# A change to a kernel

A Trainium2 kernel in Tile for eight cores. Each change is traced through the code before it is run; then its result is given, and at the end why.

## The inputs

From the reference program:

~~~python
kernel_name = 'mk_seq_postln_d1_jaxref_r4_f0de2a'
~~~

The reference program's inputs, by name, type and shape, before any split over the cores:

~~~text
L0_attn_x: bfloat16 [4, 1024, 256]
L0_attn_time_decay: bfloat16 [256]
L0_attn_time_mix_k: bfloat16 [256]
L0_attn_time_mix_v: bfloat16 [256]
L0_attn_time_mix_r: bfloat16 [256]
L0_attn_time_mix_g: bfloat16 [256]
L0_attn_W_r: bfloat16 [256, 256]
L0_attn_W_k: bfloat16 [256, 256]
L0_attn_W_v: bfloat16 [256, 256]
L0_attn_W_g: bfloat16 [256, 256]
L0_attn_W_o: bfloat16 [256, 256]
L0_attn_ln_gamma: bfloat16 [256]
L0_attn_ln_beta: bfloat16 [256]
L0_ffn_w_gate: bfloat16 [704, 256]
L0_ffn_w_up: bfloat16 [704, 256]
L0_ffn_w_down: bfloat16 [256, 704]
~~~

## The kernel

This version passes the check below. Lines that stand in the diff are not repeated here, as marked.

~~~python
# ... lines 1 to 4 stand in the diff
F32 = mybir.dt.float32
BF = mybir.dt.bfloat16
I16 = mybir.dt.int16
I32 = mybir.dt.int32
OP = mybir.AluOpType
ACT = mybir.ActivationFunctionType
AX = mybir.AxisListType
def input_shard_spec():
    allm = ("core_a", "core_b", "hbm")
    return {
        "L0_attn_x": (("core_a", "core_b"), None, None),
        "L0_ffn_w_gate": (allm, None),
        "L0_ffn_w_up": (allm, None),
        "L0_ffn_w_down": (allm, None),
    }
# ... lines 20 to 181 stand in the diff
            t = psum(BF)
# ... lines 183 to 219 stand in the diff
                in1=Dk[:], op=OP.mult)
# ... lines 221 to 280 stand in the diff
            s64 = wp.tile([128, nb], F32, name=name + "s")
            nc.vector.tensor_scalar(out=s64[:], in0=am[:], scalar1=64.0 / 6.0, scalar2=64e-12, op0=OP.mult, op1=OP.max)
# ... lines 283 to 289 stand in the diff
            nc.vector.tensor_scalar(out=M[:].bitcast(I16), in0=xs[:].bitcast(I16), scalar1=0x7F80, scalar2=0x0040, op0=OP.bitwise_and, op1=OP.bitwise_or)
            nc.vector.tensor_scalar(out=M[:], in0=M[:], scalar1=64.0, scalar2=1.5, op0=OP.mult, op1=OP.max)
            nc.vector.tensor_tensor(out=xs[:], in0=M[:], in1=xs[:], op=OP.add)
            nc.vector.tensor_tensor(out=xs[:], in0=xs[:], in1=M[:], op=OP.subtract)
            q = wp.tile([128, 16, nb], BF, name=name + "q")
            nc.vector.tensor_tensor(out=q[:], in0=xs[:], in1=sb[:].unsqueeze(1).broadcast_to([128, 16, nb]), op=OP.mult)
            return q
        nhalf = cp.tile([128, 1], F32, name="nhalf")
        nc.vector.memset(nhalf[:], -0.5)
        def stats(src, name):
            st = wp.tile([128, 6], F32, name=name + "st")
# ... lines 301 to 369 stand in the diff
            hv = hh[:].rearrange("p e b -> p b e")
            for nh in range(2):
                pg, pu = psum(), psum()
                for gu, t in ((0, pg), (1, pu)):
                    for ch in range(2):
                        k = (gu * 2 + ch) * 88
                        nc.tensor.matmul(t[:, 0:352], xqT[:, ch, :], wg[:, nh * 4:nh * 4 + 4, k:k + 88], start=(ch == 0), stop=(ch == 1))
                sg = wp.tile([128, 352], BF, name="sg")
# ... lines 378 to 402 stand in the diff
                inc = cc.remote_dma_broadcast_einops(og[:], ob[:], remote_sem=recv, repeat="R p f -> S p R f")
# ... lines 404 to 406 stand in the diff
~~~

## The check

Each version is built for the chip and then run in the instruction-level simulator with its race detector on. The run must end, and the outputs must be finite and agree with the reference within bounds. A version can fail by a data race, a semaphore race, a deadlock, NaN or inf, wrong values, a read of memory that it has not written, or a refusal by the build. The simulator fills memory that was never written with NaN and refuses most reads of bytes that still belong to an earlier tile. Tile gives a tile its slot at its first write; tiles of one tag take their slots in the order in which the code first writes them, while other ready work may be reordered; a deadlock over slots is found when the kernel is built. The race detector takes semaphore waits and drains, with what follows from them, as order. Queue order serves between TensorE's matmuls and transposes, except in the row-tile case below; on another engine it does not order a compute instruction's write after an earlier compute instruction's read, whatever the distance. It also counts as data races, when nothing orders them, two engines on one PSUM bank and 32-partition quadrant, reads included; two matmuls from different row tiles of one tiling mode into one bank and quadrant; and two Pool instructions in which different Q7 cores both read or both write the same 16 partitions, the cores being counted from each operand's start partition. A wait on an engine's compute instruction covers its earlier compute instructions. Most reads of SBUF or PSUM bytes last written under another tensor's name are refused, padding included.

## Change 1, to the kernel above

~~~diff
--- before.py
+++ after.py
@@ -1,4 +1,5 @@
 import numpy as np
+import ml_dtypes
 import concourse.bass as bass
 import concourse.tile as tile
 from concourse import mybir
@@ -20,162 +21,103 @@
 def _consts():
     p = np.arange(128)
     s = p % 64
-    cols = []
     ca = [16 * a + 7.5 for a in range(4)]
-    cols += [np.where(s // 16 <= a, -(ca[a] - s), 0.0) for a in range(4)]
+    cols = [np.where(s // 16 <= a, -(ca[a] - s), 0.0) for a in range(4)]
     cols += [np.where(s // 16 <= a, 0.0, -1.0e4) for a in range(4)]
-    cols += [np.where(s // 16 == a, -(s - ca[a]), 0.0) for a in range(4)]
-    cols += [np.where(s // 16 == a, 0.0, -1.0e4) for a in range(4)]
-    cols += [-(s + 8.5)]
     cols += [-(503.5 - (128 * m + p)) for m in range(4)]
-    cols += [(p // 16 == h) * 1.0 for h in range(8)]
+    cols += [(s // 16 == j) * 1.0 for j in range(4)]
     cols += [((p % 32) // 16 == c // 16) * 1.0 for c in range(32)]
-    cols += [(t >= s) * 1.0 for t in range(64)]
-    return np.ascontiguousarray(np.stack(cols, 1).astype(np.float32))
+    cols += [np.full(128, t - (16 * (t // 16) + 7.5)) for t in range(64)]
+    cols += [np.full(128, t + 8.5) for t in range(64)]
+    f = np.ascontiguousarray(np.stack(cols, 1).astype(np.float32))
+    eye = np.eye(128)
+    b = [eye] + [eye * (s // 16 == a)[:, None] for a in range(4)]
+    b += [(np.arange(64)[None, :] >= s[:, None]) * 1.0]
+    return f, np.ascontiguousarray(np.concatenate(b, 1).astype(ml_dtypes.bfloat16))
 def kernel(tc, ins, outs):
     nc = tc.nc
     x = ins["L0_attn_x"]
     out = outs[0]
-    cst_d = nc.inline_tensor(_consts(), name="cst_tab")
-    flag_np = np.zeros((2, 128), np.float32)
-    flag_np[0, :] = -1.0e5
+    cf, cb = _consts()
+    cst_d = nc.inline_tensor(cf, name="cst_tab")
+    cstb_d = nc.inline_tensor(cb, name="cstb_tab")
+    flag_np = np.zeros((2, 128, 3), np.float32)
+    flag_np[0, :] = [-1.0e5, 1.0, 0.0]
+    flag_np[1, :] = [0.0, 0.0, 1.0]
     flag_d = nc.inline_tensor(flag_np, name="flag_tab")
-    idn_d = nc.inline_tensor(np.eye(128, dtype=np.float32), name="idn_tab")
-    NCST = 29 + 32 + 64
+    NF, NBT = cf.shape[1], cb.shape[1]
     pid = nc.sync.partition_id()
     half = pid % 2
     with (
         tc.tile_pool(name="cst", bufs=1) as cp,
-        tc.tile_pool(name="wk", bufs=2) as wp,
+        tc.tile_pool(name="wk", bufs=3) as wp,
         tc.tile_pool(name="ps", bufs=8, space=bass.MemoryType.PSUM) as pp,
         nc.allow_low_precision("bf16 matmul operands"),
     ):
         def psum(dt=F32, name="ps"):
             return pp.tile([128, 512 if dt == F32 else 1024], dt, tag="ps", name=name)
-        xo = cp.tile([128, 4, 256], BF, name="xo")
-        nc.sync.dma_start(out=xo[:], in_=x[0, bass.ds(half * 512, 512), :].rearrange("(m p) c -> p m c", p=128))
-        xpf = cp.tile([128, 4, 256], BF, name="xpf")
-        nc.scalar.dma_start(out=xpf[:], in_=x[0, 0:512, :].rearrange("(m p) c -> p m c", p=128))
-        wsrc = ["L0_attn_W_k", "L0_attn_W_v", "L0_attn_W_r", "L0_attn_W_g", "L0_attn_W_o"]
-        wn = cp.tile([128, 5, 2, 256], BF, name="wn")
-        for i, n in enumerate(wsrc):
-            eng = [nc.scalar, nc.sync][i % 2]
-            eng.dma_start(out=wn[:, i, :, :], in_=ins[n][:, :].rearrange("(o p) c -> p o c", p=128))
-        idf = cp.tile([128, 128], F32, name="idf")
-        nc.gpsimd.dma_start(out=idf[:], in_=idn_d[:])
-        cst = cp.tile([128, NCST], F32, name="cst")
-        nc.gpsimd.dma_start(out=cst[:], in_=cst_d[:])
-        wt = cp.tile([128, 3, 176], BF, name="wt")
-        for i, n in enumerate(["L0_ffn_w_gate", "L0_ffn_w_up", "L0_ffn_w_down"]):
-            nc.gpsimd.dma_start(out=wt[:, i, :], in_=ins[n][:, :].flatten().rearrange("(p f) -> p f", p=128))
-        mixc = cp.tile([128, 4, 2], BF, name="mixc")
-        with nc.allow_non_contiguous_dma("small vectors"):
-            for i, n in enumerate(["k", "v", "r", "g"]):
-                nc.gpsimd.dma_start(out=mixc[:, i, :], in_=ins["L0_attn_time_mix_" + n][:].rearrange("(h p) -> p h", p=128))
-            xprev = cp.tile([128, 2, 2], BF, name="xprev")
-            nc.sync.dma_start(out=xprev[:, 0, :], in_=x[0, bass.ds(half * 510 + 1, 1), :].rearrange("o (h p) -> p (o h)", p=128))
-            nc.sync.dma_start(out=xprev[:, 1, :], in_=x[0, 1:2, :].rearrange("o (h p) -> p (o h)", p=128))
-            flag = cp.tile([128, 1], F32, name="flag")
-            nc.sync.dma_start(out=flag[:], in_=flag_d[bass.ds(half, 1), :].rearrange("o p -> p o"))
         td = ins["L0_attn_time_decay"]
         eb = cp.tile([128, 256], BF, name="eb")
         nc.scalar.dma_start(out=eb[:], in_=td[:].unsqueeze(0).broadcast_to([128, 256]))
-        tdp = cp.tile([128, 2, 32], BF, name="tdp")
-        for q in range(4):
-            src = td[:].rearrange("(h q c) -> q h c", h=2, q=4)[q].unsqueeze(0).broadcast_to([32, 2, 32])
-            nc.scalar.dma_start(out=tdp[32 * q:32 * q + 32, :, :], in_=src)
+        cstb = cp.tile([128, NBT], BF, name="cstb")
+        nc.scalar.dma_start(out=cstb[:], in_=cstb_d[:])
+        wn = cp.tile([128, 5, 2, 256], BF, name="wn")
+        def wload(eng, i, n):
+            eng.dma_start(out=wn[:, i, :, :], in_=ins["L0_attn_W_" + n][:, :].rearrange("(o p) c -> p o c", p=128))
+        wload(nc.scalar, 0, "k")
+        xpf = cp.tile([128, 4, 256], BF, name="xpf")
+        nc.sync.dma_start(out=xpf[:], in_=x[0, 0:512, :].rearrange("(m p) c -> p m c", p=128))
+        wload(nc.sync, 1, "v")
+        xo = cp.tile([128, 4, 256], BF, name="xo")
+        nc.sync.dma_start(out=xo[:], in_=x[0, bass.ds(half * 512, 512), :].rearrange("(m p) c -> p m c", p=128))
+        flag = cp.tile([128, 3], F32, name="flag")
+        nc.sync.dma_start(out=flag[:], in_=flag_d[bass.ds(half, 1), :, :].rearrange("o p k -> (o p) k"))
+        wload(nc.sync, 2, "r")
+        wload(nc.sync, 3, "g")
+        wload(nc.sync, 4, "o")
+        cst = cp.tile([128, NF], F32, name="cst")
+        nc.gpsimd.dma_start(out=cst[:], in_=cst_d[:])
+        mixc = cp.tile([128, 5, 2], BF, name="mixc")
+        with nc.allow_non_contiguous_dma("small vectors"):
+            for i, n in enumerate(["mix_k", "mix_v", "mix_r", "mix_g", "decay"]):
+                nc.gpsimd.dma_start(out=mixc[:, i, :], in_=ins["L0_attn_time_" + n][:].rearrange("(h p) -> p h", p=128))
+        wt = cp.tile([128, 688], BF, name="wt")
+        nc.vector.memset(wt[64:128, 0:512], 0.0)
+        nc.gpsimd.dma_start(out=wt[0:88, 0:256], in_=ins["L0_ffn_w_gate"][:, :])
+        nc.gpsimd.dma_start(out=wt[0:88, 256:512], in_=ins["L0_ffn_w_up"][:, :])
+        nc.gpsimd.dma_start(out=wt[:, 512:688], in_=ins["L0_ffn_w_down"][:, :].rearrange("r (q f) -> (r q) f", q=4))
         gam = cp.tile([128, 256], BF, name="gam")
-        nc.scalar.dma_start(out=gam[:], in_=ins["L0_attn_ln_gamma"][:].unsqueeze(0).broadcast_to([128, 256]))
+        nc.gpsimd.dma_start(out=gam[:], in_=ins["L0_attn_ln_gamma"][:].unsqueeze(0).broadcast_to([128, 256]))
         bet = cp.tile([128, 256], BF, name="bet")
-        nc.scalar.dma_start(out=bet[:], in_=ins["L0_attn_ln_beta"][:].unsqueeze(0).broadcast_to([128, 256]))
-        idb = cp.tile([128, 128], BF, name="idb")
-        nc.vector.tensor_copy(idb[:], idf[:])
-        cmask = cp.tile([128, 64], BF, name="cmask")
-        nc.vector.tensor_copy(cmask[:], cst[:, 61:125])
-        mixf = cp.tile([128, 4, 2], F32, name="mixf")
-        nc.vector.tensor_copy(mixf[:], mixc[:])
+        nc.gpsimd.dma_start(out=bet[:], in_=ins["L0_attn_ln_beta"][:].unsqueeze(0).broadcast_to([128, 256]))
+        idb = cstb[:, 0:128]
+        cmask = cstb[:, 640:704]
+        warm = cp.tile([128, 1], F32, name="warm")
+        nc.vector.memset(warm[:], 0.0)
+        warm2 = cp.tile([128, 1], F32, name="warm2")
+        nc.scalar.activation(out=warm2[:], in_=warm[:], func=ACT.Exp)
+        Sx = cp.tile([128, 2, 8, 4, 32], BF, name="Sx")
+        nc.vector.memset(Sx[:], 0.0)
+        scd = cp.tile([128, 64, 8], F32, name="scd")
+        nc.vector.memset(scd[:], 0.0)
+        mixf = cp.tile([128, 2, 4, 2], F32, name="mixf")
+        nc.vector.tensor_copy(mixf[:, 1], mixc[:, 0:4])
+        nc.vector.tensor_scalar(out=mixf[:, 0], in0=mixc[:, 0:4], scalar1=-1.0, scalar2=1.0, op0=OP.mult, op1=OP.add)
         ee = cp.tile([128, 256], F32, name="ee")
         nc.scalar.activation(out=ee[:], in_=eb[:], func=ACT.Exp)
         nc.vector.tensor_scalar(out=ee[:], in0=ee[:], scalar1=10.0, scalar2=None, op0=OP.min)
-        eep = cp.tile([128, 2, 32], F32, name="eep")
-        nc.scalar.activation(out=eep[:], in_=tdp[:], func=ACT.Exp)
-        nc.vector.tensor_scalar(out=eep[:], in0=eep[:], scalar1=10.0, scalar2=None, op0=OP.min)
         Dk = cp.tile([128, 2, 4, 128], BF, name="Dk")
-        Dp = cp.tile([128, 2, 5, 128], BF, name="Dp")
-        Dx = cp.tile([128, 4, 256], BF, name="Dx")
         ee2 = ee[:].rearrange("p (h c) -> p h c", h=2)
         for a in range(4):
             nc.scalar.activation(out=Dk[:, :, a, :], in_=ee2, func=ACT.Exp, scale=cst[:, a:a + 1], bias=cst[:, 4 + a:5 + a])
-        for m in range(4):
-            nc.scalar.activation(out=Dx[:, m, :], in_=ee[:], func=ACT.Exp, scale=cst[:, 17 + m:18 + m], bias=flag[:])
-        for a in range(4):
-            nc.scalar.activation(out=Dp[:, :, a, :], in_=ee2, func=ACT.Exp, scale=cst[:, 8 + a:9 + a], bias=cst[:, 12 + a:13 + a])
-        nc.scalar.activation(out=Dp[:, :, 4, :], in_=ee2, func=ACT.Exp, scale=cst[:, 16:17])
-        scd = cp.tile([128, 64, 8], F32, name="scd")
-        nc.vector.memset(scd[:], 0.0)
-        for b in range(1, 8):
-            nc.scalar.activation(out=scd[:, :, b], in_=eep[:].rearrange("p h c -> p (h c)"), func=ACT.Exp, scale=-64.0)
-        NB = 33
-        wtb = wt[:].rearrange("p i (b e) -> p (i b) e", e=16)
-        wam = cp.tile([128, NB], F32, name="wam")
-        nc.vector.tensor_reduce(out=wam[:], in_=wtb, axis=AX.X, op=OP.max, apply_absolute_value=True)
-        wsc = cp.tile([128, NB], F32, name="wsc")
-        nc.vector.tensor_scalar(out=wsc[:], in0=wam[:], scalar1=1.0 / 6.0, scalar2=1e-12, op0=OP.mult, op1=OP.max)
-        wri = cp.tile([128, NB], F32, name="wri")
-        nc.vector.reciprocal(out=wri[:], in_=wsc[:])
-        nc.vector.tensor_scalar(out=wri[:], in0=wri[:], scalar1=float(1.0 - 2.0 ** -22), scalar2=None, op0=OP.mult)
-        wxn = cp.tile([128, NB, 16], F32, name="wxn")
-        nc.vector.tensor_tensor(out=wxn[:], in0=wtb, in1=wri[:].unsqueeze(2).broadcast_to([128, NB, 16]), op=OP.mult)
-        wM = cp.tile([128, NB, 16], F32, name="wM")
-        wMi = wM[:].bitcast(I32)
-        nc.vector.tensor_scalar(out=wMi, in0=wxn[:].bitcast(I32), scalar1=0x7F800000, scalar2=0x00400000, op0=OP.bitwise_and, op1=OP.bitwise_or)
-        nc.vector.tensor_scalar(out=wM[:], in0=wM[:], scalar1=1.5, scalar2=None, op0=OP.max)
-        C22 = float(2.0 ** 22)
-        nc.vector.scalar_tensor_tensor(out=wxn[:], in0=wM[:], scalar=C22, in1=wxn[:], op0=OP.mult, op1=OP.add)
-        nc.vector.scalar_tensor_tensor(out=wxn[:], in0=wM[:], scalar=-C22, in1=wxn[:], op0=OP.mult, op1=OP.add)
-        wq = cp.tile([128, 3, 176], BF, name="wq")
-        nc.vector.tensor_tensor(out=wq[:].rearrange("p i (b e) -> p (i b) e", e=16), in0=wxn[:],
-                                in1=wsc[:].unsqueeze(2).broadcast_to([128, NB, 16]), op=OP.mult)
-        wscr = nc.dram_tensor("wscr", [3, 128 * 176], BF, kind="Internal")
-        nc.sync.dma_start(out=wscr[:, :].rearrange("i (p f) -> p i f", p=128), in_=wq[:])
-        wr = cp.tile([88, 2, 256], BF, name="wr")
-        nc.sync.dma_start(out=wr[:], in_=wscr[0:2, :].rearrange("i (r c) -> r i c", r=88))
-        wd = cp.tile([32, 704], BF, name="wd")
-        nc.sync.dma_start(out=wd[:], in_=wscr[2, :].rearrange("(r c) -> r c", r=32))
-        ws = cp.tile([128, 544], BF, name="ws")
-        tp = psum(BF)
-        wrp = cp.tile([88, 2, 256], BF, name="wrp")
-        for gu in range(2):
-            nc.vector.tensor_copy(wrp[:, gu, :].rearrange("r (e b) -> r e b", e=16), wr[:, gu, :].rearrange("r (b e) -> r e b", e=16))
-            for ch in range(2):
-                k = gu * 2 + ch
-                nc.tensor.transpose(tp[:, k * 88:k * 88 + 88], wrp[:, gu, ch * 128:ch * 128 + 128], idb[0:88, 0:88])
-        nc.scalar.copy(out=ws[:, 0:352], in_=tp[:, 0:352])
-        tp2 = psum(BF)
-        wdp = cp.tile([32, 704], BF, name="wdp")
-        nc.vector.tensor_copy(wdp[:].rearrange("r (e b) -> r e b", e=16), wd[:].rearrange("r (b e) -> r e b", e=16))
-        nc.vector.memset(ws[64:128, 512:544], 0.0)
-        for kt in range(6):
-            n = 128 if kt < 5 else 64
-            nc.tensor.transpose(tp2[0:n, kt * 32:kt * 32 + 32], wdp[:, kt * 128:kt * 128 + n], idb[0:32, 0:32])
-        nc.scalar.copy(out=ws[:, 352:512], in_=tp2[:, 0:160])
-        nc.scalar.copy(out=ws[0:64, 512:544], in_=tp2[0:64, 160:192])
-        wg = cp.tile([128, 8, 544], BF, name="wg")
-        with tc.collective(replica_groups=[list(range(8))], shared_outs=[wg[:]], sems=1) as cc:
-            (recv,) = cc.sems
-            inc = cc.remote_dma_broadcast_einops(wg[:], ws[:], remote_sem=recv, repeat="R p f -> S p R f")
-            cc.wait_inc(recv, inc, acquire=[wg[:]])
-        def load_xT(xt, prev_col, name):
-            xT = cp.tile([128, 2, 513], BF, name=name)
-            nc.vector.tensor_copy(xT[:, :, 0], prev_col)
+        def load_xT(xt, name):
+            xT = cp.tile([128, 2, 514], BF, name=name)
             t = psum(BF)
             for h in range(2):
                 for m in range(4):
-                    nc.tensor.transpose(t[:, (h * 4 + m) * 128:(h * 4 + m + 1) * 128], xt[:, m, h * 128:h * 128 + 128], idb[:])
+                    nc.tensor.transpose(t[:, (h * 4 + m) * 128:(h * 4 + m + 1) * 128], xt[:, m, h * 128:h * 128 + 128], idb)
             nc.vector.tensor_copy(xT[:, :, 1:513], t[:].rearrange("p (h c) -> p h c", h=2))
-            xx = cp.tile([128, 2, 512], BF, name=name + "x")
-            nc.vector.tensor_tensor(out=xx[:], in0=xT[:, :, 0:512], in1=xT[:, :, 1:513], op=OP.subtract)
-            return xT, xx
+            return xT
         WT = cp.tile([128, 2, 2, 4, 256], BF, name="WT")
         WoT = cp.tile([128, 2, 256], BF, name="WoT")
         def wtrans(i):
@@ -183,37 +125,33 @@
             for ch in range(2):
                 for oh in range(2):
                     nc.tensor.transpose(t[:, ch * 256 + oh * 128:ch * 256 + oh * 128 + 128],
-                                        wn[:, i, oh, ch * 128:ch * 128 + 128], idb[:])
+                                        wn[:, i, oh, ch * 128:ch * 128 + 128], idb)
             tv = t[:, 0:512].rearrange("p (h c) -> p h c", h=2)
             if i == 4:
                 nc.scalar.mul(out=WoT[:], in_=tv, mul=0.5)
                 return
-            nc.scalar.copy(out=WT[:, :, 0, i, :], in_=tv)
             for ch in range(2):
-                nc.vector.tensor_scalar(out=WT[:, ch, 1, i, :], in0=tv[:, ch, :], scalar1=mixf[:, i, ch:ch + 1], scalar2=None, op0=OP.mult)
-        for i in range(2):
-            wtrans(i)
-        xTp, xxp = load_xT(xpf, xprev[:, 1, :], "xTp")
-        xTo, xxo = load_xT(xo, xprev[:, 0, :], "xTo")
-        for i in range(2, 5):
-            wtrans(i)
-        def kv_proj(xT, xx, m):
+                nc.scalar.activation(out=WT[:, ch, 0, i, :], in_=tv[:, ch, :], func=ACT.Copy, scale=mixf[:, 0, i, ch:ch + 1])
+                nc.vector.tensor_scalar(out=WT[:, ch, 1, i, :], in0=tv[:, ch, :], scalar1=mixf[:, 1, i, ch:ch + 1], scalar2=None, op0=OP.mult)
+        xTp = load_xT(xpf, "xTp")
+        nc.vector.tensor_copy(xTp[:, :, 0], xTp[:, :, 2])
+        wtrans(0)
+        wtrans(1)
+        xTo = load_xT(xo, "xTo")
+        nc.vector.tensor_scalar(out=xTo[:, :, 0], in0=xTp[:, :, 2], scalar1=flag[:, 1:2], scalar2=None, op0=OP.mult)
+        nc.vector.scalar_tensor_tensor(out=xTo[:, :, 0], in0=xTp[:, :, 512], scalar=flag[:, 2:3], in1=xTo[:, :, 0], op0=OP.mult, op1=OP.add)
+        wtrans(2)
+        def kv_proj(xT, m):
             t = psum()
             for j in range(4):
                 ch, mx = j % 2, j // 2
-                l = xT[:, ch, 1 + m * 128:1 + m * 128 + 128] if mx == 0 else xx[:, ch, m * 128:m * 128 + 128]
+                l = xT[:, ch, 1 - mx + m * 128:1 - mx + m * 128 + 128]
                 nc.tensor.matmul(t[:], l, WT[:, ch, mx, 0:2, :].rearrange("p i c -> p (i c)"), start=(j == 0), stop=(j == 3))
             return t
-        vP = cp.tile([128, 4, 256], BF, name="vP")
-        kP = cp.tile([128, 4, 256], BF, name="kP")
-        for m in range(4):
-            t = kv_proj(xTp, xxp, m)
-            nc.scalar.copy(out=vP[:, m, :], in_=t[:, 256:512])
-            nc.vector.tensor_tensor(out=kP[:, m, :], in0=t[:, 0:256], in1=Dx[:, m, :], op=OP.mult)
         kO = cp.tile([128, 4, 2, 256], BF, name="kO")
         kv = cp.tile([128, 4, 2, 4, 128], BF, name="kv")
-        for m in range(4):
-            t = kv_proj(xTo, xxo, m)
+        def own_kv(m):
+            t = kv_proj(xTo, m)
             nc.scalar.copy(out=kO[:, m, :, :], in_=t[:].rearrange("p (i c) -> p i c", i=2))
             nc.vector.tensor_tensor(
                 out=kv[:, m], in0=kO[:, m, 0, :].rearrange("p (h c) -> p h c", h=2).unsqueeze(2).broadcast_to([128, 2, 4, 128]),
@@ -221,60 +159,135 @@
         rT = cp.tile([128, 2, 512], BF, name="rT")
         vT = cp.tile([128, 2, 512], BF, name="vT")
         gT = cp.tile([128, 2, 512], BF, name="gT")
-        rbd = cp.tile([128, 2, 8, 512], BF, name="rbd")
+        rz = cp.tile([128, 2, 4, 512], BF, name="rz")
         def tproj(i, oh):
             t = psum()
             for j in range(4):
                 ch, mx = j % 2, j // 2
-                r_ = xTo[:, ch, 1:513] if mx == 0 else xxo[:, ch, :]
-                nc.tensor.matmul(t[:], WT[:, ch, mx, i, oh * 128:oh * 128 + 128], r_, start=(j == 0), stop=(j == 3))
+                nc.tensor.matmul(t[:], WT[:, ch, mx, i, oh * 128:oh * 128 + 128], xTo[:, ch, 1 - mx:513 - mx], start=(j == 0), stop=(j == 3))
             return t
+        own_kv(0)
         for oh in range(2):
             t = tproj(1, oh)
             nc.scalar.copy(out=vT[:, oh, :], in_=t[:])
             t = tproj(2, oh)
             nc.scalar.copy(out=rT[:, oh, :], in_=t[:])
-            for h in range(8):
-                nc.vector.tensor_scalar(out=rbd[:, oh, h, :], in0=rT[:, oh, :], scalar1=cst[:, 21 + h:22 + h], scalar2=None, op0=OP.mult)
+            for j in range(4):
+                nc.vector.tensor_scalar(out=rz[:, oh, j, :], in0=rT[:, oh, :], scalar1=cst[:, 12 + j:13 + j], scalar2=None, op0=OP.mult)
+        for m in range(1, 4):
+            own_kv(m)
+        Dx = cp.tile([128, 4, 256], BF, name="Dx")
+        vP = cp.tile([128, 4, 256], BF, name="vP")
+        kP = cp.tile([128, 4, 256], BF, name="kP")
+        for m in range(4):
+            nc.scalar.activation(out=Dx[:, m, :], in_=ee[:], func=ACT.Exp, scale=cst[:, 8 + m:9 + m], bias=flag[:, 0:1])
+            t = kv_proj(xTp, m)
+            nc.scalar.copy(out=vP[:, m, :], in_=t[:, 256:512])
+            nc.vector.tensor_tensor(out=kP[:, m, :], in0=t[:, 0:256], in1=Dx[:, m, :], op=OP.mult)
+        eep = cp.tile([128, 2, 32], F32, name="eep")
+        for q in range(4):
+            nc.gpsimd.tensor_copy(eep[32 * q:32 * q + 32], ee[:].rearrange("p (h q c) -> p q h c", h=2, q=4)[32 * q:32 * q + 32, q])
+        nc.scalar.activation(out=scd[:, :, 1:8], in_=eep[:].rearrange("p h c -> p (h c)").unsqueeze(2).broadcast_to([128, 64, 7]), func=ACT.Exp, scale=-64.0)
+        wtrans(3)
+        ec = cp.tile([128, 2], F32, name="ec")
+        nc.scalar.activation(out=ec[:], in_=mixc[:, 4, :], func=ACT.Exp)
+        nc.vector.tensor_scalar(out=ec[:], in0=ec[:], scalar1=10.0, scalar2=-1.0, op0=OP.min, op1=OP.mult)
+        ET = cp.tile([128, 2, 2, 64], BF, name="ET")
+        for kind in range(2):
+            for hf in range(2):
+                nc.scalar.activation(out=ET[:, kind, hf, :], in_=cst[:, 48 + 64 * kind:112 + 64 * kind], func=ACT.Exp, scale=ec[:, hf:hf + 1])
         for oh in range(2):
             t = tproj(3, oh)
             nc.scalar.activation(out=gT[:, oh, :], in_=t[:], func=ACT.Tanh, scale=0.5)
-        uE = psum()
-        uO = psum()
-        uP = psum()
+        nc.vector.tensor_scalar(out=gT[:], in0=gT[:], scalar1=1.0, scalar2=None, op0=OP.add)
+        GE = cp.tile([128, 2, 2, 512], BF, name="GE")
         for hf in range(2):
-            for pr in range(4):
-                c0 = hf * 128 + pr * 32
-                for m in range(4):
-                    nc.tensor.matmul(uP[32 * pr:32 * pr + 32, hf * 32:hf * 32 + 32], vP[:, m, c0:c0 + 32], kP[:, m, c0:c0 + 32],
-                                     start=(m == 0), stop=(m == 3), tile_position=(0, 32 * pr))
-        for c2 in range(2):
-            u = (uE, uO)[c2]
-            r0 = 64 * c2
+            for kind in range(2):
+                nc.vector.tensor_tensor(
+                    out=GE[:, kind, hf, :].rearrange("p (b t) -> p b t", t=64), in0=gT[:, hf, :].rearrange("p (b t) -> p b t", t=64),
+                    in1=ET[:, kind, hf, :].unsqueeze(1).broadcast_to([128, 8, 64]), op=OP.mult)
+        wtrans(4)
+        def states():
+            uE, uO, uP = psum(), psum(), psum()
+            for c2 in range(2):
+                u = (uE, uO)[c2]
+                r0 = 64 * c2
+                for hf in range(2):
+                    for pr in range(4):
+                        c0 = hf * 128 + pr * 32
+                        for m in range(4 - c2):
+                            col = hf * 128 + (m + c2) * 32
+                            nc.tensor.matmul(u[32 * pr:32 * pr + 32, col:col + 32], kO[r0:r0 + 64, m, 1, c0:c0 + 32],
+                                             kv[r0:r0 + 64, m, hf, 3, pr * 32:pr * 32 + 32], start=True, stop=True,
+                                             tile_position=(r0, 32 * pr))
             for hf in range(2):
                 for pr in range(4):
                     c0 = hf * 128 + pr * 32
-                    for m in range(4 - c2):
-                        col = hf * 128 + (m + c2) * 32
-                        nc.tensor.matmul(u[32 * pr:32 * pr + 32, col:col + 32], kO[r0:r0 + 64, m, 1, c0:c0 + 32],
-                                         kv[r0:r0 + 64, m, hf, 3, pr * 32:pr * 32 + 32], start=True, stop=True,
-                                         tile_position=(r0, 32 * pr))
-        sc1 = cp.tile([128, 2, 32, 8], F32, name="sc1")
-        pm = cst[:, 29:61].unsqueeze(1).broadcast_to([128, 4, 32])
-        for hf in range(2):
-            ev = sc1[:, hf].rearrange("p c (b two) -> p two b c", two=2)
-            nc.vector.tensor_tensor(out=ev[:, 1], in0=uE[:, hf * 128:hf * 128 + 128].rearrange("p (b c) -> p b c", b=4), in1=pm, op=OP.mult)
-            nc.vector.tensor_tensor(out=ev[:, 0, 1:4], in0=uO[:, hf * 128 + 32:hf * 128 + 128].rearrange("p (b c) -> p b c", b=3), in1=pm[:, 0:3], op=OP.mult)
-            nc.vector.tensor_tensor(out=ev[:, 0, 0], in0=uP[:, hf * 32:hf * 32 + 32], in1=cst[:, 29:61], op=OP.mult)
-        S = cp.tile([128, 2, 32, 8], BF, name="S")
-        nc.vector.tensor_tensor_scan(out=S[:].rearrange("p h c b -> p (h c b)"), data0=scd[:].rearrange("p c b -> p (c b)"),
-                                     data1=sc1[:].rearrange("p h c b -> p (h c b)"), initial=0.0, op0=OP.mult, op1=OP.add)
-        Sx = cp.tile([128, 2, 8, 4, 32], BF, name="Sx")
-        nc.gpsimd.memset(Sx[:], 0.0)
-        for pr in range(4):
-            sl = slice(32 * pr, 32 * pr + 32)
-            for hf in range(2):
-                nc.vector.tensor_copy(Sx[sl, hf, :, pr, :], S[sl, hf].rearrange("p c b -> p b c"))
+                    for m in range(4):
+                        nc.tensor.matmul(uP[32 * pr:32 * pr + 32, hf * 32:hf * 32 + 32], vP[:, m, c0:c0 + 32], kP[:, m, c0:c0 + 32],
+                                         start=(m == 0), stop=(m == 3), tile_position=(0, 32 * pr))
+            sc1 = cp.tile([128, 2, 32, 8], F32, name="sc1")
+            pm = cst[:, 16:48].unsqueeze(1).broadcast_to([128, 4, 32])
+            for hf in range(2):
+                ev = sc1[:, hf].rearrange("p c (b two) -> p two b c", two=2)
+                nc.vector.tensor_tensor(out=ev[:, 1], in0=uE[:, hf * 128:hf * 128 + 128].rearrange("p (b c) -> p b c", b=4), in1=pm, op=OP.mult)
+                nc.vector.tensor_tensor(out=ev[:, 0, 1:4], in0=uO[:, hf * 128 + 32:hf * 128 + 128].rearrange("p (b c) -> p b c", b=3), in1=pm[:, 0:3], op=OP.mult)
+                nc.vector.tensor_tensor(out=ev[:, 0, 0], in0=uP[:, hf * 32:hf * 32 + 32], in1=cst[:, 16:48], op=OP.mult)
+            S = cp.tile([128, 2, 32, 8], BF, name="S")
+            nc.vector.tensor_tensor_scan(out=S[:].rearrange("p h c b -> p (h c b)"), data0=scd[:].rearrange("p c b -> p (c b)"),
+                                         data1=sc1[:].rearrange("p h c b -> p (h c b)"), initial=0.0, op0=OP.mult, op1=OP.add)
+            for pr in range(4):
+                sl = slice(32 * pr, 32 * pr + 32)
+                for hf in range(2):
+                    cpy = nc.vector.tensor_copy if hf == 0 else nc.scalar.copy
+                    cpy(out=Sx[sl, hf, :, pr, :], in_=S[sl, hf].rearrange("p c b -> p b c"))
+        NB = 43
+        wg = cp.tile([128, 8, 544], BF, name="wg")
+        def weights():
+            wtb = wt[:].rearrange("p (b e) -> p b e", e=16)
+            wam = cp.tile([128, NB], F32, name="wam")
+            nc.vector.tensor_reduce(out=wam[:], in_=wtb, axis=AX.X, op=OP.max, apply_absolute_value=True)
+            wsc = cp.tile([128, NB], F32, name="wsc")
+            nc.vector.tensor_scalar(out=wsc[:], in0=wam[:], scalar1=1.0 / 6.0, scalar2=1e-12, op0=OP.mult, op1=OP.max)
+            wri = cp.tile([128, NB], F32, name="wri")
+            nc.vector.reciprocal(out=wri[:], in_=wsc[:])
+            nc.vector.tensor_scalar(out=wri[:], in0=wri[:], scalar1=float(1.0 - 2.0 ** -22), scalar2=None, op0=OP.mult)
+            wxn = cp.tile([128, NB, 16], F32, name="wxn")
+            nc.gpsimd.tensor_tensor(out=wxn[:], in0=wtb, in1=wri[:].unsqueeze(2).broadcast_to([128, NB, 16]), op=OP.mult)
+            wM = cp.tile([128, NB, 16], F32, name="wM")
+            C22 = float(2.0 ** 22)
+            nc.vector.tensor_scalar(out=wM[:].bitcast(I32), in0=wxn[:].bitcast(I32), scalar1=0x7F800000, scalar2=0x00400000, op0=OP.bitwise_and, op1=OP.bitwise_or)
+            nc.vector.tensor_scalar(out=wM[:], in0=wM[:], scalar1=1.5, scalar2=C22, op0=OP.max, op1=OP.mult)
+            nc.gpsimd.tensor_tensor(out=wxn[:], in0=wM[:], in1=wxn[:], op=OP.add)
+            nc.gpsimd.tensor_tensor(out=wxn[:], in0=wxn[:], in1=wM[:], op=OP.subtract)
+            wq = cp.tile([128, 2, 16, 16], BF, name="wq")
+            wqd = cp.tile([128, 11, 16], BF, name="wqd")
+            for gu in range(2):
+                nc.gpsimd.tensor_tensor(out=wq[0:88, gu].rearrange("p e b -> p b e"), in0=wxn[0:88, gu * 16:gu * 16 + 16],
+                                        in1=wsc[0:88, gu * 16:gu * 16 + 16].unsqueeze(2).broadcast_to([88, 16, 16]), op=OP.mult)
+            nc.gpsimd.tensor_tensor(out=wqd[:], in0=wxn[:, 32:43], in1=wsc[:, 32:43].unsqueeze(2).broadcast_to([128, 11, 16]), op=OP.mult)
+            wd = cp.tile([32, 704], BF, name="wd")
+            nc.sync.dma_start(out=wd[:].rearrange("r (q f) -> r q f", q=4), in_=wqd[:].rearrange("p b e -> p (b e)"))
+            ws = cp.tile([128, 544], BF, name="ws")
+            tp = psum(BF)
+            for gu in range(2):
+                for ch in range(2):
+                    k = gu * 2 + ch
+                    nc.tensor.transpose(tp[:, k * 88:k * 88 + 88], wq[0:88, gu].rearrange("p e b -> p (e b)")[:, ch * 128:ch * 128 + 128], idb[0:88, 0:88])
+            nc.scalar.copy(out=ws[:, 0:352], in_=tp[:, 0:352])
+            tp2 = psum(BF)
+            wdp = cp.tile([32, 704], BF, name="wdp")
+            nc.vector.tensor_copy(wdp[:].rearrange("r (e b) -> r e b", e=16), wd[:].rearrange("r (b e) -> r e b", e=16))
+            nc.vector.memset(ws[64:128, 512:544], 0.0)
+            for kt in range(6):
+                n = 128 if kt < 5 else 64
+                nc.tensor.transpose(tp2[0:n, kt * 32:kt * 32 + 32], wdp[:, kt * 128:kt * 128 + n], idb[0:32, 0:32])
+            nc.scalar.copy(out=ws[:, 352:512], in_=tp2[:, 0:160])
+            nc.scalar.copy(out=ws[0:64, 512:544], in_=tp2[0:64, 160:192])
+            with tc.collective(replica_groups=[list(range(8))], shared_outs=[wg[:]], sems=1) as cc:
+                (recv,) = cc.sems
+                inc = cc.remote_dma_broadcast_einops(wg[:], ws[:], remote_sem=recv, repeat="R p f -> S p R f")
+                cc.wait_inc(recv, inc, acquire=[wg[:]])
         def quant(src, nb, name):
             am = wp.tile([128, nb], F32, name=name + "am")
             nc.vector.tensor_reduce(out=am[:], in_=src.rearrange("p e b -> p b e"), axis=AX.X, op=OP.max, apply_absolute_value=True)
@@ -283,7 +296,7 @@
             r64 = wp.tile([128, nb], BF, name=name + "r")
             nc.vector.reciprocal(out=r64[:], in_=s64[:])
             sb = wp.tile([128, nb], BF, name=name + "sb")
-            nc.vector.tensor_copy(sb[:], s64[:])
+            nc.gpsimd.tensor_copy(sb[:], s64[:])
             xs = wp.tile([128, 16, nb], BF, name=name + "xs")
             nc.vector.tensor_tensor(out=xs[:], in0=src, in1=r64[:].unsqueeze(1).broadcast_to([128, 16, nb]), op=OP.mult)
             M = wp.tile([128, 16, nb], BF, name=name + "M")
@@ -301,69 +314,75 @@
             nc.vector.bn_stats(out=st[:], in_=src)
             mv = wp.tile([128, 2], F32, name=name + "mv")
             nc.vector.bn_aggr(out=mv[:], in_=st[:])
+            rs = wp.tile([128, 1], F32, name=name + "rs")
             ve = wp.tile([128, 1], F32, name=name + "ve")
             nc.vector.tensor_scalar(out=ve[:], in0=mv[:, 1:2], scalar1=1e-5, scalar2=None, op0=OP.add)
-            rs = wp.tile([128, 1], F32, name=name + "rs")
             nc.gpsimd.tensor_tensor(out=rs[:], in0=ve[:], in1=nhalf[:], op=OP.pow)
-            return mv, rs
-        for m in range(4):
+            nb = wp.tile([128, 1], F32, name=name + "nb")
+            nc.vector.scalar_tensor_tensor(out=nb[:], in0=mv[:, 0:1], scalar=-1.0, in1=rs[:], op0=OP.mult, op1=OP.mult)
+            return rs, nb
+        def tile_stages(m):
             pA = [psum(), psum()]
             for hf in range(2):
                 for c2 in range(2):
                     t0 = m * 128 + c2 * 64
-                    nc.tensor.matmul(pA[hf][64 * c2:64 * c2 + 64, :], vT[:, hf, t0:t0 + 64],
-                                     rbd[:, hf, :, t0:t0 + 64], start=True, stop=True, tile_position=(0, 64 * c2))
-            Am = wp.tile([128, 2, 8, 64], BF, name="Am")
-            for hf in range(2):
-                nc.scalar.copy(out=Am[:, hf], in_=pA[hf][:].rearrange("p (h t) -> p h t", h=8))
-            Am2 = wp.tile([128, 16, 64], BF, name="Am2")
-            nc.vector.tensor_tensor(out=Am2[:], in0=Am[:].rearrange("p f h t -> p (f h) t"),
-                                    in1=cmask[:].unsqueeze(1).broadcast_to([128, 16, 64]), op=OP.mult)
-            pO = [psum(), psum()]
-            for c2 in range(2):
-                rows = slice(64 * c2, 64 * c2 + 64)
-                for hf in range(2):
-                    ov = pO[hf][:].rearrange("p (a h i) -> p h a i", a=4, h=8)
-                    for h in range(8):
-                        nc.tensor.matmul(ov[rows, h], Am2[rows, hf * 8 + h, :], kv[rows, m, hf, :, h * 16:h * 16 + 16],
-                                         start=True, stop=True, tile_position=(64 * c2, 64 * c2))
-            pI = psum()
-            for c2 in range(2):
-                t0 = m * 128 + c2 * 64
-                for hf in range(2):
-                    nc.tensor.matmul(pI[64 * c2:64 * c2 + 64, hf * 128:hf * 128 + 128], rT[:, hf, t0:t0 + 64],
-                                     Sx[:, hf, 2 * m + c2].rearrange("p q c -> p (q c)"), start=True, stop=True, tile_position=(0, 64 * c2))
-            Oc = wp.tile([128, 2, 5, 128], BF, name="Oc")
-            for hf in range(2):
-                nc.scalar.copy(out=Oc[:, hf, 0:4, :], in_=pO[hf][:].rearrange("p (a c) -> p a c", a=4))
-            nc.scalar.copy(out=Oc[:, :, 4, :], in_=pI[:, 0:256].rearrange("p (h c) -> p h c", h=2))
-            Om = wp.tile([128, 2, 5, 128], BF, name="Om")
-            nc.vector.tensor_tensor(out=Om[:], in0=Oc[:], in1=Dp[:], op=OP.mult)
-            pT = psum()
-            for hf in range(2):
-                for a in range(5):
-                    nc.tensor.matmul(pT[:, hf * 128:hf * 128 + 128], Om[:, hf, a, :], idb[:], start=(a == 0), stop=(a == 4))
-            ag = wp.tile([128, 2, 128], BF, name="ag")
-            nc.vector.scalar_tensor_tensor(out=ag[:], in0=gT[:, :, m * 128:m * 128 + 128], scalar=1.0,
-                                           in1=pT[:, 0:256].rearrange("p (h c) -> p h c", h=2), op0=OP.add, op1=OP.mult)
-            pY = psum()
-            for ch in range(2):
-                nc.tensor.matmul(pY[:, 0:256], ag[:, ch, :], WoT[:, ch, :], start=(ch == 0), stop=(ch == 1))
-            mv, rs = stats(pY[:, 0:256], "l1")
+                    for g in range(2):
+                        nc.tensor.matmul(pA[g][64 * c2:64 * c2 + 64, hf * 256:hf * 256 + 256], vT[64 * g:64 * g + 64, hf, t0:t0 + 64],
+                                         rz[64 * g:64 * g + 64, hf, :, t0:t0 + 64], start=True, stop=True, tile_position=(64 * g, 64 * c2))
+            Am = wp.tile([128, 8, 64], BF, name="Am")
+            Am2 = wp.tile([128, 2, 8, 64], BF, name="Am2")
+            mk = cmask.unsqueeze(1).broadcast_to([128, 8, 64])
+            nc.scalar.copy(out=Am[:], in_=pA[1][:].rearrange("p (h t) -> p h t", h=8))
+            nc.vector.tensor_tensor(out=Am2[:, 0], in0=pA[0][:].rearrange("p (h t) -> p h t", h=8), in1=mk, op=OP.mult)
+            nc.gpsimd.tensor_tensor(out=Am2[:, 1], in0=Am[:], in1=mk, op=OP.mult)
             xb = wp.tile([128, 256], F32, name="xb")
             nc.gpsimd.tensor_tensor(out=xb[:], in0=xo[:, m, :], in1=bet[:], op=OP.add)
+            yield
+            pO = [psum(), psum()]
+            for g in range(2):
+                for c2 in range(2):
+                    rows = slice(64 * c2, 64 * c2 + 64)
+                    for hf in range(2):
+                        ov = pO[hf][:].rearrange("p (a h i) -> p h a i", a=4, h=8)
+                        for j in range(4):
+                            h = 4 * g + j
+                            nc.tensor.matmul(ov[rows, h], Am2[rows, g, hf * 4 + j, :], kv[rows, m, hf, :, h * 16:h * 16 + 16],
+                                             start=True, stop=True, tile_position=(64 * c2, 64 * c2))
+            Oc = wp.tile([128, 2, 4, 128], BF, name="Oc")
+            for hf in range(2):
+                nc.scalar.copy(out=Oc[:, hf], in_=pO[hf][:].rearrange("p (a c) -> p a c", a=4))
+            yield
+            pT = psum()
+            for hf in range(2):
+                for c2 in range(2):
+                    t0 = m * 128 + c2 * 64
+                    nc.tensor.matmul(pT[:, 256 + hf * 128 + c2 * 64:256 + hf * 128 + c2 * 64 + 64],
+                                     Sx[:, hf, 2 * m + c2].rearrange("p q c -> p (q c)"), rT[:, hf, t0:t0 + 64], start=True, stop=True)
+            for hf in range(2):
+                for a in range(4):
+                    nc.tensor.matmul(pT[:, hf * 128:hf * 128 + 128], Oc[:, hf, a, :], cstb[:, 128 + a * 128:256 + a * 128], start=(a == 0), stop=(a == 3))
+            ug = wp.tile([128, 2, 2, 128], BF, name="ug")
+            nc.vector.tensor_tensor(out=ug[:], in0=pT[:].rearrange("p (k h t) -> p k h t", k=2, h=2), in1=GE[:, :, :, m * 128:m * 128 + 128], op=OP.mult)
+            pY = psum()
+            for k in range(4):
+                nc.tensor.matmul(pY[:, 0:256], ug[:, k // 2, k % 2, :], WoT[:, k % 2, :], start=(k == 0), stop=(k == 3))
+            rs, nb = stats(pY[:, 0:256], "l1")
+            y = wp.tile([128, 256], F32, name="y")
+            nc.scalar.activation(out=y[:], in_=pY[:, 0:256], func=ACT.Identity, scale=rs[:], bias=nb[:])
             z = wp.tile([128, 256], F32, name="z")
-            nc.vector.scalar_tensor_tensor(out=z[:], in0=pY[:, 0:256], scalar=mv[:, 0:1], in1=gam[:], op0=OP.subtract, op1=OP.mult)
-            nc.vector.scalar_tensor_tensor(out=z[:], in0=z[:], scalar=rs[:], in1=xb[:], op0=OP.mult, op1=OP.add)
-            mv, rs = stats(z[:], "l2")
+            nc.gpsimd.tensor_tensor(out=z[:], in0=y[:], in1=gam[:], op=OP.mult)
+            nc.gpsimd.tensor_tensor(out=z[:], in0=z[:], in1=xb[:], op=OP.add)
+            yield
+            rs, nb = stats(z[:], "l2")
             x1 = wp.tile([128, 16, 16], BF, name="x1")
-            nc.vector.tensor_scalar(out=x1[:].rearrange("p e b -> p b e"), in0=z[:].rearrange("p (b e) -> p b e", e=16),
-                                    scalar1=mv[:, 0:1], scalar2=rs[:], op0=OP.subtract, op1=OP.mult)
+            nc.scalar.activation(out=x1[:].rearrange("p e b -> p b e"), in_=z[:].rearrange("p (b e) -> p b e", e=16),
+                                 func=ACT.Identity, scale=rs[:], bias=nb[:])
             xq = quant(x1[:], 16, "xq")
+            yield
             tq = psum(BF)
             xqf = xq[:].rearrange("p e b -> p (e b)")
             for ch in range(2):
-                nc.tensor.transpose(tq[:, ch * 128:ch * 128 + 128], xqf[:, ch * 128:ch * 128 + 128], idb[:])
+                nc.tensor.transpose(tq[:, ch * 128:ch * 128 + 128], xqf[:, ch * 128:ch * 128 + 128], idb)
             xqT = wp.tile([128, 2, 128], BF, name="xqT")
             nc.scalar.copy(out=xqT[:], in_=tq[:, 0:256].rearrange("p (h c) -> p h c", h=2))
             hh = wp.tile([128, 16, 44], BF, name="hh")
@@ -378,25 +397,26 @@
                 nc.scalar.activation(out=sg[:], in_=pg[:, 0:352], func=ACT.Silu)
                 nc.vector.tensor_tensor(out=hv[:, nh * 22:nh * 22 + 22, :], in0=pu[:, 0:352].rearrange("p (b e) -> p b e", e=16),
                                         in1=sg[:].rearrange("p (b e) -> p b e", e=16), op=OP.mult)
+            yield
             hq = quant(hh[:], 44, "hq")
+            yield
             hqf = hq[:].rearrange("p e b -> p (e b)")
             th = psum(BF)
             for kt in range(6):
                 n = 128 if kt < 5 else 64
-                nc.tensor.transpose(th[0:n, kt * 128:kt * 128 + 128], hqf[:, kt * 128:kt * 128 + n], idb[:])
+                nc.tensor.transpose(th[0:n, kt * 128:kt * 128 + 128], hqf[:, kt * 128:kt * 128 + n], idb)
             hqT = wp.tile([128, 6, 128], BF, name="hqT")
             nc.scalar.copy(out=hqT[:, 0:5], in_=th[:, 0:640].rearrange("p (k c) -> p k c", k=5))
             nc.scalar.copy(out=hqT[0:64, 5], in_=th[0:64, 640:768])
             pD = psum()
+            nc.tensor.matmul(pD[:, 0:256], idb, x1[:].rearrange("p e b -> p b e"), start=True, stop=False)
             for kt in range(6):
                 n = 128 if kt < 5 else 64
-                nc.tensor.matmul(pD[:, 0:256], hqT[0:n, kt, :], wg[0:n, :, 352 + kt * 32:384 + kt * 32], start=(kt == 0), stop=(kt == 5))
-            z2 = wp.tile([128, 256], F32, name="z2")
-            nc.vector.tensor_tensor(out=z2[:].rearrange("p (b e) -> p b e", e=16), in0=pD[:, 0:256].rearrange("p (b e) -> p b e", e=16),
-                                    in1=x1[:].rearrange("p e b -> p b e"), op=OP.add)
-            mv, rs = stats(z2[:], "l3")
+                nc.tensor.matmul(pD[:, 0:256], hqT[0:n, kt, :], wg[0:n, :, 352 + kt * 32:384 + kt * 32], start=False, stop=(kt == 5))
+            rs, nb = stats(pD[:, 0:256], "l3")
             ob = wp.tile([128, 256], BF, name="ob")
-            nc.vector.tensor_scalar(out=ob[:], in0=z2[:], scalar1=mv[:, 0:1], scalar2=rs[:], op0=OP.subtract, op1=OP.mult)
+            nc.scalar.activation(out=ob[:], in_=pD[:, 0:256], func=ACT.Identity, scale=rs[:], bias=nb[:])
+            yield
             og = wp.tile([128, 8, 256], BF, name="og")
             with tc.collective(replica_groups=[list(range(8))], shared_outs=[og[:]], sems=1) as cc:
                 (recv,) = cc.sems
@@ -404,3 +424,11 @@
                 cc.wait_inc(recv, inc, acquire=[og[:]])
             ov = out[:, :, :].rearrange("b (h m p) c -> m p (b h) c", h=2, m=4, p=128)[m]
             nc.sync.dma_start(out=ov, in_=og[:])
+            yield
+        states()
+        weights()
+        gens = [tile_stages(m) for m in range(4)]
+        for step in range(8 + 2 * 3):
+            for m in range(4):
+                if 0 <= step - 2 * m < 8:
+                    next(gens[m])
~~~

### Trace

1. Hunks, in order.
- `_consts` now returns an fp32 table `f` and a bf16 table `b`, so column numbers move.
- `flag` widens to three columns, and pool `wk` goes to `bufs=3`.
- Loads are reordered and `wt` becomes [128, 688]. `xprev`, `tdp`, `idf` and `Dp` go.
- `load_xT` loses its difference tensor, and `wtrans` scales both weight copies.
- `rbd` becomes `rz`; `ET` and `GE` are new; `eep` is copied on Pool.
- `states()` and `weights()` become functions. The DRAM scratch `wscr` becomes an SBUF-to-SBUF DMA.
- `quant` and `stats` move work to Pool, and `stats` returns `rs, nb`.
- The tile loop becomes a generator of eight stages, driven by a 14-step loop.

2. Table columns. `f` holds 4+4 (0-7), 4 (8-11), 4 (12-15), 32 (16-47), 64 (48-111) and 64 (112-175). The uses are `a`, `4 + a`, `8 + m`, `12 + j`, `16:48` and `48 + 64 * kind:112 + 64 * kind`, and all land. `b` holds 128 + 4*128 + 64 = 704 columns. `cmask = cstb[:, 640:704]` and the masked identities at `128 + a * 128` match.

3. Token shift. The old form was W*cur + mix*W*(prev-cur), that is (1-mix)W*cur + mix*W*prev. The new `mixf[:, 0]` is -mix+1 and feeds slot 0. `1 - mx` selects column 1 (cur) for mx=0 and column 0 (prev) for mx=1. These agree. Column 0 of `xTp` takes column 2, which is time 1, as the old `x[0, 1:2]` did. For `xTo`, half 0 has flags (1, 0) and takes time 1. Half 1 has (0, 1) and takes column 512, time 511, and 510+1 = 511. Column 513 is never written; the widest read is `1:513`.

4. Does the transposed decay equal the old one? Old: row t multiplied by exp(-ee(t-ca)) under its own block a, plus exp(-ee(t+8.5)) for the carried state. New: masked identity a picks rows of block a while `pT` transposes, then `GE` multiplies by (tanh+1)*ET. `ec` is -min(exp(decay), 10) per channel, from `mixc[:, 4, :]` loaded as "decay". ET kind 0 uses t-ca and kind 1 uses t+8.5. The exponent reaches at most 75, within bf16 range. `pT` columns are k*256+h*128+t, matching `GE[:, :, :, m*128:...]`. Algebra closed.

5. Accumulation in `pT`. Four single matmuls with `start=True` fill 256:512, then two groups of four fill 0:128 and 128:256. Each start clears bits over the bank but keeps data, as the Trainium skill's PSUM page states. The finished groups are not added to afterwards, so nothing is lost. `pD` opens with `idb` times `x1` under `start=True`, and the six later matmuls have `start=False`: one group.

6. Row tiles in `pA`. `tile_position=(64 * g, 64 * c2)` writes `pA[g]`, so each bank sees one row tile: g=0 only rows 0, g=1 only rows 64. In `pO` row tile 64*c2 writes output rows 64*c2, so the quadrants differ. `uE` and `uO` are separate tiles. Head index: rz block j is nonzero where (p%64)//16 = j, partitions 64g onward give h = 4g+j, and `Am2[rows, g, hf * 4 + j, :]` with `h = 4 * g + j` agrees.

7. Two engines on one bank. `pA[1]` is read by ACT, `pA[0]` by DVE. `pY` and `pD` are read by DVE `bn_stats`, then by ACT, whose `scale=rs` and `bias=nb` come from that result, so they are ordered. In `kv_proj` for `xTp`, ACT and DVE read halves of one bank; Tile serializes a same-bank pair within a tensor.

8. Slots over the interleave. Eight yields per generator: tile 0 runs steps 0-7, tile 3 runs 6-13, and range(14) covers both. Every PSUM tile is written and read inside one stage, so no later first write must precede its release. For `wk`: `xb` of m=0 is written at step 0 and read at step 2; m=3 wants that slot at step 6. `x1` of m=0 is written at step 3 and last read at step 6 by `pD`; m=3 writes at step 9. `Am2` lives one step. No cycle. `nb` inside `stats` is a local and does not touch `quant`'s argument.

9. Weights. 88*256 gate rows fill `wt[0:88, 0:256]`. Partitions 64-127 are zeroed first; the overlap at 64-87 is a write after write that Tile tracks. Down is 32 x 704 as (r q) f = 128 x 176. 688/16 = 43 = NB. Zero blocks give scale 1e-12 and reciprocal 1e12, finite. `wq` rows 88-127 are unwritten, and only `wq[0:88, gu]` is read. `ws`: 0:352, 352:512, and 512:544 by halves are all written.

10. Is the DMA into `wd` sound? Destination is [32, 4, 176], source [128, 176]; both count 22528 elements, and p = 4r+q keeps the order. Each side takes partitions from dim 0 only, so addressing is legal. Whether the builder demands equal shapes is not in the printed lines; the element counts agree.

11. States. `uE` columns m*32 for four m, and `uO` columns 32-127 for three, cover the reads. `Sx` is zeroed by DVE, then DVE writes hf 0 and ACT hf 1, on disjoint bytes. `eep` block q takes ee[h*128+q*32+c], equal to the old `tdp`. `scd` column 0 stays zero.

12. Pool cores. `nc.gpsimd.tensor_copy(eep[32 * q:32 * q + 32], ...)` starts at 32, 64 and 96, so cores 0-1 serve partitions that cores 2-7 serve in full-width Pool work such as `xb` and `wxn`. Could those meet unordered? The copies read `ee` and write `eep`; no other Pool instruction reads `ee` or touches `eep`. In code order the first masked Pool product waits on ACT's `Am`, behind the `scd` Exp, which waited for the copies; `wxn` or `xb` might be scheduled earlier. On shared bytes there is no conflict. If partitions alone count, an exposure remains that the printed lines do not settle.

13. Space is roughly 170 KiB of 208, not near. Pool operands are all SBUF. Activation scales and biases are [128,1] fp32.

14. Weighing: algebra, bit handling, row tiles and slots close. Residual risks are the `eep` copies first, then the `wd` DMA shapes. The riskiest new access is the `eep` copy; on bytes it closes at the `scd` activation that alone reads `eep`. The forecast is a pass, with a data race as the main alternative.

Verdict before the run: it passes the check (chance of passing: 66 in 100).

### Result

The version passed the check.

## Why change 1 passed

A near version read memory that it had not written, or went out of bounds:

~~~text
concourse.bass_interp.WorkerFailure: Worker process crashed during simulation: 1 (exit code 1), 2 (exit code 1), 3 (exit code 1), 4 (exit code 1), 5 (exit code 1), 6 (exit code 1), 7 (exit code 1), 8 (exit code 1)
Worker 1 raised RuntimeError: Attempt to read data for sbuf tensor wt_129 (id: 14) accessed memory that's partially uninitialized
(The other workers' errors are in this exception's `raised`, and on stderr.)
~~~

From that version to this one:

~~~diff
--- before.py
+++ after.py
@@ -83,4 +83,5 @@
                 nc.gpsimd.dma_start(out=mixc[:, i, :], in_=ins["L0_attn_time_" + n][:].rearrange("(h p) -> p h", p=128))
         wt = cp.tile([128, 688], BF, name="wt")
+        nc.vector.memset(wt[64:128, 0:512], 0.0)
         nc.gpsimd.dma_start(out=wt[0:88, 0:256], in_=ins["L0_ffn_w_gate"][:, :])
         nc.gpsimd.dma_start(out=wt[0:88, 256:512], in_=ins["L0_ffn_w_up"][:, :])
@@ -315,5 +316,7 @@
             nc.vector.bn_aggr(out=mv[:], in_=st[:])
             rs = wp.tile([128, 1], F32, name=name + "rs")
-            nc.vector.tensor_scalar(out=rs[:], in0=mv[:, 1:2], scalar1=1e-5, scalar2=-0.5, op0=OP.add, op1=OP.pow)
+            ve = wp.tile([128, 1], F32, name=name + "ve")
+            nc.vector.tensor_scalar(out=ve[:], in0=mv[:, 1:2], scalar1=1e-5, scalar2=None, op0=OP.add)
+            nc.gpsimd.tensor_tensor(out=rs[:], in0=ve[:], in1=nhalf[:], op=OP.pow)
             nb = wp.tile([128, 1], F32, name=name + "nb")
             nc.vector.scalar_tensor_tensor(out=nb[:], in0=mv[:, 0:1], scalar=-1.0, in1=rs[:], op0=OP.mult, op1=OP.mult)
~~~

The easiest place to break is the new layout of `wt`. The two DMAs into `wt[0:88, 0:256]` and `wt[0:88, 256:512]` leave rows 88 to 127 of columns 0 to 511 without data, while `nc.vector.tensor_reduce(out=wam[:], in_=wtb, ...)` reads all 128 partitions and all 688 columns. The old `wt` of [128, 3, 176] was filled whole by its three DMAs, so it had no such gap.

The line that closes it is `nc.vector.memset(wt[64:128, 0:512], 0.0)`. It covers rows 88 to 127. Rows 64 to 87 are rewritten by the DMAs, which stand after it in the code; Tile tracks that write-after-write. `wt[:, 512:688]` is filled on all 128 partitions by the down DMA.

The near version lacks the memset and stops at `wt_129`, "partially uninitialized". The message does not name the reader; likely it is that `tensor_reduce`, the first in code order. The deciding rule, that a read of unwritten bytes such as this one is refused, comes from the check and the message. With the memset the idle rows are zeros, the scale floor of 1e-12 keeps the reciprocal finite, and only `wq[0:88, gu]` is used later.

On a chip. No chip run of this version is shown, and a pass in the simulator leaves that open.

The trace in hindsight. The forecast was right. Step 9 decided it: it saw that partitions 64-127 are zeroed first, that the DMAs rewrite 64-87, and that only rows 0-87 of `wq` are read.

False: step 13, "Activation scales and biases are [128,1] fp32". The `scd` Exp has `scale=-64.0` and the Tanh `scale=0.5`, both immediates. Also false: step 1's "`quant` and `stats` move work to Pool", as to `stats`; its `pow` is an unchanged line of the diff and already ran on Pool, so only the `sb` copy of `quant` moves. Step 11's "equal to the old `tdp`" is false too: `tdp` held the decay before the Exp and the cap at 10, and the new `eep` equals the old `eep`.

Step 10's doubt about the `wd` DMA shapes is settled: it built and ran. Step 12 left open whether sharing partitions alone counts against the `eep` copies; by the check it does, where nothing orders the two instructions. The detector reported nothing, so by that rule the copies were ordered against the full-width Pool work on this schedule. Step 10 rested on unknown builder behaviour.

To carry over. When loads into a tile are re-laid so that they no longer fill every partition, compare each full-height read of that tile with the rows written, and check that a fill of the remainder stands before any DMA it overlaps.
